# Four-layer graph neural network over 100,000 nodes and 50,000 edges

A Trainium2 kernel in raw Bass, and a series of changes to it. Each change is traced through the code, then its result is given.

Node features live in SBUF as `x` and `h`, 784 nodes to a partition, and each layer normalises `x` into `h` in seven chunks and stores `h` to the DRAM tensor `table`. The edge stage of a layer walks 55 groups of eight slots: SP loads records into a ring of four `rec` buffers, and Pool gathers the rows of `table` that they name into `rows[k]` by indirect DMA. Vector, Scalar and Tensor engines turn these rows into messages, PE multiplies `spread` by `at_lo` into `psK`, and the Vector engine's `run` carries sums from tile to tile before SP stores them to a scan tensor. After the fourth edge layer an update stage works through the chunks, adds `h` and the step to `x`, and stores the output. Order between engines comes from hand-placed semaphores; in the edge stage most awaited counts are computed from layer and group.

## The inputs

The reference program's inputs, by name, type and shape:

~~~text
x: float32 [100000, 16]
src: int32 [50000]
dst: int32 [50000]
edge_attr_2: float32 [50000, 2]
edge_attr_8: float32 [50000, 8]
edge_weight: float32 [50000]
node_vec1: float32 [100000, 1]
L0_gnn_weight: float32 [16]
L0_gnn_self_loop_weight: float32 []
L1_gnn_weight: float32 [4, 4, 16, 16]
L2_gnn_ln_g_n: float32 [16]
L2_gnn_ln_b_n: float32 [16]
L2_gnn_We_n: float32 [8, 128]
L2_gnn_be_n: float32 [128]
L2_gnn_Wr_n: float32 [16, 8]
L2_gnn_b_n: float32 [8]
L2_gnn_ln_g_r: float32 [16]
L2_gnn_ln_b_r: float32 [16]
L2_gnn_We_r: float32 [8, 128]
L2_gnn_be_r: float32 [128]
L2_gnn_Wr_r: float32 [16, 8]
L2_gnn_b_r: float32 [8]
L3_gnn_W_msg_tp: float32 [16, 8, 16]
L3_gnn_W_msg_lin: float32 [16, 16]
L3_gnn_W_upd_tp: float32 [16, 16, 16]
L3_gnn_W_upd_lin: float32 [16, 16]
~~~

## The kernel

This version passes the check below. Parts that the changes do not touch are left out, as marked.

~~~python
import concourse.bass as bass
from concourse import mybir
from contextlib import ExitStack
P = 128
N, E, D = 100000, 50000, 16
COLS = 784
NPAD = P * COLS
BC = 16
NB = COLS // BC
BW = BC * D
ROWS = 3
JB = 17
NBS = ROWS * JB
JW = JB * 28
CH = 112
NCH = COLS // CH
CW = CH * D
PER = CH // BC
FULL = N // COLS
LAST = N - FULL * COLS
WIDE = FULL // 16 * 16
ET = E // P
REST = E - ET * P
EC = 392
VS, GS = 14, 28
NAT = ET + 1
T = 440
G = 8
GROUPS = T // G
RING = 4
FD, FS = 21, 13
D_EW, D_SRC, D_LO, D_HI, D_REV, D_FWD = 0, 1, 2, 3, 4, 12
S_FWD, S_UV, S_DST, S_LO, S_HI = 0, 8, 10, 11, 12
T2 = 8
A9 = T2 + 1
HALF = 8
ZW = T
EPS = 1e-5
class Steps:
    def __init__(self, eng, sem):
        self.eng, self.sem, self.k = eng, sem, 0
    def did(self, instruction):
        self.k += 1
        instruction.then_inc(self.sem, 1)
    def settle(self):
        self.eng.wait_ge(self.sem, self.k)
def build_gnn(nc, x_in, src_in, dst_in, attr2_in, attr8_in, attr8_rev_in, ew_in, w0_in, slw_in, w1_in,
              g_n_in, b_n_in, We_n_in, be_n_in, Wr_n_in, bias_n_in,
# ... lines 49 to 51 left out
    ALU, ACT, AX = mybir.AluOpType, mybir.ActivationFunctionType, mybir.AxisListType
    NORM_MSG = float((D * T2) ** -0.5)
    NORM_UPD = float((D * D) ** -0.5)
    NORM_LIN = float(D ** -0.5)
    ctx = ExitStack()
    with ctx:
        def sb(name, shape, dt=f32):
            return ctx.enter_context(nc.sbuf_tensor(name, shape, dt))
        def sem(name):
            return ctx.enter_context(nc.semaphore(name))
        table = nc.dram_tensor("table", (NPAD, D), f32)
        rec_by = [nc.dram_tensor("edges_by_dst", (P * T, FD), f32),
                  nc.dram_tensor("edges_by_src", (P * T, FS), f32)]
        scan = [nc.dram_tensor(f"scan{s}", (P, T * BW), f32) for s in range(2)]
        scan_by_column = nc.dram_tensor("scan_by_column", (P, T * BW), f32)
# ... lines 67 to 101 left out
        def stage(words, dt=f32):
            nonlocal at
            at += words
            ap = x[:, at - words:at]
            return ap.bitcast(dt) if dt != f32 else ap
        ids = [stage(EC, i32), stage(EC, i32)]
        ew_s = stage(EC)
        a2_s, a8_s, r8_s = stage(EC * 2), stage(EC * T2), stage(EC * T2)
        ki = [stage(EC, i32) for _ in range(6)]
        OH = h[:, 0:NBS * EC // 2].bitcast(bf16).rearrange("p (j u) -> p j u", j=NBS)
        JG = NBS * GS
        before_g, value = work[:, 0:JG], work[:, JG:2 * JG]
        wa = 4 * JG
        tiny = [work[:, wa + 64 * i:wa + 64 * i + NBS] for i in range(4)]
        tiny_i = work[:, wa + 256:wa + 256 + NBS].bitcast(i32)
        posf = [work[:, wa + 320 + 32 * i:wa + 320 + 32 * i + GS] for i in range(2)]
        posi = [work[:, wa + 384 + 32 * i:wa + 384 + 32 * i + GS].bitcast(i32) for i in range(6)]
        first128 = work[:, wa + 600:wa + 600 + P]
        first_col = work[:, wa + 728:wa + 729]
        onesf = work[:, wa + 730:wa + 730 + P]
        zeros = work[:, wa + 860:wa + 860 + ZW]
        iotaT = work[:, wa + 1310:wa + 1310 + T]
        hitT = work[:, wa + 1760:wa + 1760 + T]
        keyb = [work[:, wa + 2210 + 196 * s:wa + 2406 + 196 * s].bitcast(bf16) for s in range(2)]
        at_lo = [work[:, i * 1024:(i + 1) * 1024] for i in range(2)]
        spread = [work[:, 2048 + i * G * BW:2048 + (i + 1) * G * BW] for i in range(2)]
        tin = [work[:, i * CW:(i + 1) * CW] for i in range(2)]
        sq = [work[:, (2 + i) * CW:(3 + i) * CW] for i in range(2)]
        nat_at = 0
        def late(words):
            nonlocal nat_at
            nat_at += words
            return natD[:, nat_at - words:nat_at]
        W1 = late(2048)
        W2 = [late(576), late(576)]
        W3 = late(1024)
        Wroot = [late(P), late(P)]
# ... lines 139 to 145 left out
        W4 = W1
        uA = prod[:, 0:CW]
        assert nat_at <= NAT * FD, nat_at
        sq2 = work[:, 7168:7168 + CW]
        small2 = natS[:, 4096:4096 + 4 * CH]
        outer, outerT = prod[:, 1024:1536], prod[:, 1536:2048]
        wide = [natS[:, i * 1024:(i + 1) * 1024] for i in range(4)]
        sums_in = [work[:, i * 2048:(i + 1) * 2048] for i in range(2)]
        siluT, tC = work[:, 4096:4096 + CW], work[:, 4096 + CW:4096 + 2 * CW]
        tD = natD[:, 2048:2048 + CW]
        halves = [prod[:, i * 512:(i + 1) * 512] for i in range(4)]
        in_natS = [natS[:, i * 2048:(i + 1) * 2048] for i in range(2)]
        accs = [[prod, work[:, 6144:8192]], in_natS, in_natS, [work[:, 7168:9216], in_natS[1]]]
        psK = ctx.enter_context(nc.psum_tensor("psK", [P, 2048], f32))
        psX = ctx.enter_context(nc.psum_tensor("psX", [P, 2048], f32))
# ... lines 161 to 191 left out
        stored = sem("stored")
        dve_step = sem("dve_step")
        names = ("taken", "outer", "bandT", "bandS", "prod", "used", "preact", "silu", "hats", "hatsraw",
                 "abs", "lo", "spread", "summed", "run")
        lacks = [("outer", "bandT", "bandS", "prod", "used", "preact", "silu", "hats", "hatsraw"),
                 ("taken", "preact", "silu"),
                 ("taken", "outer", "preact", "silu", "hats", "hatsraw"),
                 ("taken", "outer", "hats", "hatsraw")]
        ed = [{n: sem(f"e{l}_{n}") for n in names if n not in lacks[l]} for l in range(4)]
        gath = [sem(f"gath{k}") for k in range(RING)]
        rec_in = [sem(f"rec{k}") for k in range(RING)]
        run_out = [sem(f"out{p}") for p in range(2)]
        nnames = ("load0", "load1", "scaled", "mixed", "relu", "took", "center", "square", "varsum", "sdev", "norm",
                  "floor", "center2", "square2", "varsum2", "store")
        lacks = [("load0", "load1", "scaled", "mixed", "relu", "took", "floor", "center2", "square2", "varsum2"),
                 ("floor", "center2", "square2", "varsum2"), ("scaled", "mixed", "varsum"),
                 ("scaled", "mixed", "relu", "floor", "center2", "square2", "varsum2")]
        nd = [{n: sem(f"n{l}_{n}") for n in nnames if n not in lacks[l]} for l in range(4)]
        unames = ("load0", "load1", "filled", "emptied", "prod", "used", "half", "preact", "silu", "resid", "done")
        up = {n: sem(f"u_{n}") for n in unames}
        root_s = {n: sem(f"r_{n}") for n in ("rows", "rowsS", "sums", "added")}
        def v3(ap, f=D):
            return ap.rearrange("p (u f) -> p u f", f=f)
        def node_rows(t):
            return t.ap().rearrange("(p c) f -> p (c f)", p=P)
        def slots(s):
            return rec_by[s].ap().rearrange("(p t) f -> p (t f)", p=P)
        def at_chunk(t, c):
            return t[:, c * CW:(c + 1) * CW]
        FIELDS = [FD, FS]
        ORDER = [0, 1, 0, 1]
        LO, HI, ROW = [D_LO, S_LO], [D_HI, S_HI], [D_SRC, S_DST]
        def field(l, k, f, n=1):
            F = FIELDS[ORDER[l]]
            return v3(rec[k][:, 0:G * F], F)[:, :, f:f + n]
        def turns(g, n):
            return g // n + 1
        def past(l, k, n):
            return l * ((GROUPS - k + n - 1) // n)
        def fetched(l, g):
            return 16 * (past(l, g % RING, RING) + turns(g, RING))
        def gathered(l, g):
            return 16 * G * (past(l, g % RING, RING) + turns(g, RING))
        def kept_runs(l, g):
            return 16 * (past(l, g % 2, 2) + turns(g, 2))
        MASKS = 12
        CLEARED = 12
        IDS = 16 * 4
        ATTRS = 16 * 8
        SMALL = 16 * 2
        WEIGHTS = 16 * (2 + 8 * 13)
        LATE = 16 * 9
        NATIVE = 16 * NAT
        def last_run(c):
            return max(GROUPS - 2, (T - 1 - (NB - PER * (c + 1))) // G)
        TWOS = COLS // 8 - GROUPS
        def root_block(g):
            return (2 * g, 2) if g < TWOS else (g + TWOS, 1)
        QUADS = CH // 4
        DEEP = 4
        LAG = DEEP - 1
        PARTS = [(0, 4), (4, 3), (7, 4), (11, 3)]
        def bank_S(c, j):
            return 8 * c + j
        def bank_U(c, j):
            return 8 * c + 4 + j
        def products(q):
            return (wide[q % DEEP].rearrange("p (u k i) -> p u k i", k=D, i=D),
                    halves[q % DEEP].rearrange("p (u k i) -> p u k i", k=D, i=D // 2))
        block = ctx.enter_context(nc.Block())
        @block.sync
        def _(sp):
            def load(o, i, signal):
                sp.dma_start(o, i).then_inc(signal, 16)
            sp.wait_ge(cleared, CLEARED)
            with nc.allow_non_contiguous_dma(reason="the last column of edges and small weights"):
# ... lines 268 to 275 left out
                def empty(s):
                    sp.dma_start(slots(s).rearrange("p (k w) -> p k w", w=ZW),
                                 zeros[:, None, :].to_broadcast([P, FIELDS[s] * T // ZW, ZW]))\
                        .then_inc(zeroed[s], 16)
# ... lines 280 to 305 left out
                for l in range(4):
                    s, e = ORDER[l], ed[l]
                    F = FIELDS[s]
                    def fetch(g):
                        sp.dma_start(rec[g % RING][:, 0:G * F], slots(s)[:, g * (G * F):(g + 1) * (G * F)])\
                            .then_inc(rec_in[g % RING], 16)
                    def keep_run(g):
                        sp.wait_ge(e["run"], G * g + G)
                        to = scan_by_column if l == 3 else scan[l % 2]
                        sp.dma_start(to.ap()[:, g * (G * BW):(g + 1) * (G * BW)], accs[l][g % 2])\
                            .then_inc(run_out[g % 2], 16)
                    if l < 2:
                        sp.wait_ge(placed[l], NATIVE)
# ... lines 319 to 330 left out
                    def runs_out(g):
                        for q in (g - 1, g):
                            sp.wait_ge(run_out[q % 2], kept_runs(l, q))
                    def block_sums(c):
                        if l < 3:
# ... lines 336 to 347 left out
                    for g in range(GROUPS - RING - 1, GROUPS - 1):
                        keep_run(g)
                    sp.wait_ge(e["summed"], GROUPS * G)
                    for c in range(NCH):
                        if c == 1:
# ... lines 353 to 358 left out
        def _(pool):
            pool.memset(ident[:, :], 0.0).then_inc(masks, 1)
            pool.memset(lower[:, :], 1.0).then_inc(masks, 1)
            pool.memset(rowmask[:, :], 1.0).then_inc(masks, 1)
            pool.memset(padmask[:, :], 1.0).then_inc(masks, 1)
            pool.memset(allones[:, :], 1.0).then_inc(masks, 1)
            pool.iota(iota1[:, :], pattern=[[1, P]], base=1, channel_multiplier=0,
                      allow_small_or_imprecise_dtypes=True).then_inc(masks, 1)
            pool.iota(iotaT, pattern=[[1, T]], base=0, channel_multiplier=0,
                      allow_small_or_imprecise_dtypes=True).then_inc(masks, 1)
            pool.wait_ge(masks, 4)
            pool.affine_select(out=ident[:, :], in_=ident[:, :], compare_op=ALU.not_equal, fill=1.0, base=0,
                               pattern=[[-1, P]], channel_multiplier=1).then_inc(masks, 1)
# ... lines 372 to 375 left out
            pool.affine_select(out=rowmask[:, :], in_=rowmask[:, :], compare_op=ALU.is_ge, fill=0.0, base=0,
                               pattern=[[-D, 8]], channel_multiplier=1).then_inc(masks, 1)
            pool.wait_ge(masks, MASKS - 1)
            pool.affine_select(out=rowmask[:, :], in_=rowmask[:, :], compare_op=ALU.is_ge, fill=0.0, base=D - 1,
                               pattern=[[D, 8]], channel_multiplier=-1).then_inc(masks, 1)
            def place(s):
                F, nat = FIELDS[s], (natD, natS)[s]
                pool.wait_ge(zeroed[s], 16)
                pool.wait_ge(copied, 6)
                for v in range(VS):
                    pool.wait_ge(places[s], v + 1)
                    for u in range(v * GS, min(v * GS + GS, NAT)):
                        n = REST if u == ET else P
                        pool.indirect_dma_start(
                            out=rec_by[s].ap(), out_offset=bass.IndirectOffsetOnAxis(ap=pos[s][0:n, u:u + 1], axis=0),
                            in_=nat[0:n, u * F:(u + 1) * F], in_offset=None).then_inc(placed[s], 16)
            place(0)
            for l in range(4):
                e = ed[l]
                used = e[("taken", "outer", "bandT", "bandT")[l]]
                F, f = FIELDS[ORDER[l]], ROW[ORDER[l]]
                pool.wait_ge(nd[l]["store"], 16 * NCH)
                for g in range(GROUPS):
                    k = g % RING
                    pool.wait_ge(rec_in[k], fetched(l, g))
                    if g >= RING:
                        pool.wait_ge(used, g - RING + 1)
                    for u in range(G):
                        pool.indirect_dma_start(
                            out=rows[k][:, u * D:(u + 1) * D], out_offset=None, in_=table.ap(),
                            in_offset=bass.IndirectOffsetOnAxis(
                                ap=rec[k][:, u * F + f:u * F + f + 1].bitcast(i32), axis=0))\
                            .then_inc(gath[k], 16)
                if l == 0:
                    place(1)
            def finish(c):
                xs = x[:, bass.ds(c * CW, CW)]
                pool.wait_ge(up["emptied"], bank_U(c, 3) + 1)
                pool.wait_ge(up["resid"], c + 1)
                nc.gpsimd.tensor_tensor(xs, xs, tC, ALU.add).then_inc(up["done"], 1)
            def update(c, first):
                xs = x[:, bass.ds(c * CW, CW)]
                for q in range(QUADS):
                    if q == 17 and not first:
                        finish(c - 1)
                    if q == 21:
                        nc.gpsimd.tensor_tensor(xs, xs, h[:, bass.ds(c * CW, CW)], ALU.add).then_inc(up["resid"], 1)
                    w, hf = products(q)
                    pool.wait_ge(up["used"], c * QUADS + (q + 1))
                    nc.gpsimd.tensor_tensor(hf, w[:, :, :, 0:8], w[:, :, :, 8:16], ALU.add).then_inc(up["half"], 1)
            update(0, True)
            for c in range(1, NCH):
                update(c, False)
        @block.tensor
        def _(pe):
            pe.wait_ge(masks, MASKS)
# ... lines 432 to 450 left out
            for l in range(4):
# ... lines 452 to 461 left out
                def sums_of(q, tiles):
                    par = q % 2
                    for t in tiles:
                        o = t * BW
                        lo = at_lo[par][:, t * P:(t + 1) * P]
                        if l == 3:
                            for half in range(2):
                                k = nc.tensor.matmul(psK[:, o + half * P:o + (half + 1) * P],
                                                     spread[par][:, o + half * P:o + (half + 1) * P], lo,
                                                     start=True, stop=True)
                        else:
                            k = nc.tensor.matmul(psK[:, o:o + BW], lo, spread[par][:, o:o + BW], start=True, stop=True)
                        k.then_inc(e["summed"], 1)
                def sums(q, half):
                    if half == 0:
                        pe.wait_ge(e["spread"], q + 1)
                        pe.wait_ge(e["lo"], q + 1)
                    if q:
                        pe.wait_ge(e["run"], q * G + (4 * half + 4 - G))
                    sums_of(q, range(4 * half, 4 * half + 4))
                def late_product(g, m):
                    s, row, high, w = parts[m]
                    if g == 1:
                        pe.wait_ge(e["used"], m + 1)
                    elif g > 1:
                        pe.wait_ge(e["run"], (g - 2) * G + 2 * (m - 1))
                    nc.tensor.matmul(psK[:, (m - 2) * 512:(m - 2) * 512 + w.shape[1]],
                                     featT[row:row + high, s * P:(s + 1) * P], w[row:row + high, :],
                                     start=True, stop=True).then_inc(e["prod"], 1)
                def upper_sums(g):
                    pe.wait_ge(e["spread"], g)
                    pe.wait_ge(e["lo"], g)
                    if g > 1:
                        pe.wait_ge(e["run"], (g - 1) * G)
                    sums_of(g - 1, range(4, 8))
                def lower_sums(g):
                    for b in range(2):
                        pe.wait_ge(e["used"], g * n + 3 + b)
                        sums_of(g - 1, (2 * b, 2 * b + 1))
                def product(g, m):
                    s, row, high, w = parts[m]
                    if g:
                        pe.wait_ge(e["used"], (g - 1) * n + (m + 1))
                    nc.tensor.matmul(psP[m % 2][:, 0:w.shape[1]], featT[row:row + high, s * P:(s + 1) * P],
                                     w[row:row + high, :],
                                     start=True, stop=True).then_inc(e["prod"], 1)
                def root_rows(g):
                    pe.wait_ge(root_s["rows"], g + 1)
                    for b in range(root_block(g)[1]):
                        nc.tensor.transpose(psT[:, 256 + b * P:256 + (b + 1) * P], rootH[:, b * P:(b + 1) * P],
                                            ident[:, :])
                def root_products(g):
                    pe.wait_ge(root_s["rowsS"], g + 1)
                    if g:
                        pe.wait_ge(root_s["added"], g)
                    for b in range(root_block(g)[1]):
                        for s in range(2):
                            kk = nc.tensor.matmul(psR[:, b * P:(b + 1) * P],
# ... lines 520 to 522 left out
                def outer_products(g):
                    pe.wait_ge(e["outer"], g + 1)
                    for m in range(4):
                        a = nc.tensor.transpose(psT[:, m * P:(m + 1) * P], outer[:, m * P:(m + 1) * P], ident[:, :])
                    a.then_inc(e["bandT"], 1)
                    pe.wait_ge(e["bandS"], g + 1)
                    if g:
                        pe.wait_ge(e["used"], g)
                    for m in range(4):
                        a = nc.tensor.matmul(psP[0][:, m * P:(m + 1) * P], outerT[:, m * P:(m + 1) * P], W1[:, 0:P],
                                             start=True, stop=True)
                    a.then_inc(e["prod"], 1)
                for g in range(GROUPS):
                    k = g % RING
                    if l == 1:
                        outer_products(g)
                    elif l:
                        pe.wait_ge(gath[k], gathered(l, g))
                        if l == 2:
                            root_rows(g)
                        nc.tensor.transpose(psT[:, (k % 2) * P:(k % 2 + 1) * P], rows[k][:, :], ident[:, :])\
                            .then_inc(e["bandT"], 1)
                        pe.wait_ge(e["bandS"], g + 1)
                        for m in range(2):
                            product(g, m)
                    if l == 2:
                        for m in range(2, 4):
# ... lines 550 to 554 left out
                    elif g:
                        for half in range(2):
                            sums(g - 1, half)
                sums(GROUPS - 1, 0)
                sums(GROUPS - 1, 1)
                if l == 1:
                    pe.wait_ge(late_in, LATE)
# ... lines 562 to 564 left out
            def next_bank(n):
                if n >= 4:
                    pe.wait_ge(up["emptied"], n - 3)
                return (n % 4) * 512
            def silu_rows(c, j):
                pe.wait_ge(up["silu"], 2 * c + (1 + j // 2))
                o = next_bank(bank_S(c, j))
                b0, nb = PARTS[j]
                for b in range(nb):
                    k = nc.tensor.transpose(psK[:, o + b * P:o + (b + 1) * P], tC[:, (b0 + b) * P:(b0 + b + 1) * P],
                                            ident[:, :])
                k.then_inc(up["filled"], 1)
            def step_update(c, j):
                o = next_bank(bank_U(c, j))
                b0, nb = PARTS[j]
                for b in range(nb):
                    k = nc.tensor.matmul(psK[:, o + b * P:o + (b + 1) * P],
                                         siluT[:, (b0 + b) * P:(b0 + b + 1) * P], Wfin, start=True, stop=True)
                k.then_inc(up["filled"], 1)
            def step(c, first):
                for q in range(QUADS):
                    if not first:
# ... lines 587 to 608 left out
        def _(act):
            S = nc.scalar
# ... lines 611 to 619 left out
            def square(n, c, which=""):
                act.wait_ge(n["center" + which], c + 1)
                S.activation(sq2 if which else sq[c % 2], at_chunk(h, c), ACT.Square).then_inc(n["square" + which], 1)
            def root(n, c):
                act.wait_ge(n["varsum"], c + 1)
                S.activation(sdevs[c % 2], var, ACT.Sqrt, bias=eps[:, :], scale=1.0 / D).then_inc(n["sdev"], 1)
            def store(n, c):
                act.wait_ge(n["norm"], c + 1)
                act.dma_start(at_chunk(node_rows(table), c), at_chunk(h, c)).then_inc(n["store"], 16)
            def nodes(l):
                n = nd[l]
                def scaled(c):
                    if c:
                        act.wait_ge(n["took"], c)
                    S.activation(mixb, at_chunk(h, c), ACT.Copy, scale=slw1[:, :]).then_inc(n["scaled"], 1)
                def relu(c):
                    act.wait_ge(n["mixed"], c + 1)
                    S.activation(mixb, mixb, ACT.Relu).then_inc(n["relu"], 1)
                def odd_sums(c):
                    for q in (last_run(c) - 1, last_run(c)):
                        act.wait_ge(run_out[q % 2], kept_runs(0, q))
                    if c >= 2:
                        act.wait_ge(n["mixed"], c - 1)
                    for j in range(0, PER):
                        t = act.value_load(last[0][0:1, bass.ds(j + c * PER, 1)], min_val=0, max_val=T - 1)
                        act.dma_start(tin[1][:, bass.ds(j * BW, BW)], scan[0].ap()[:, bass.ds(t * BW, BW)])\
                            .then_inc(n["load1"], 16)
                if l == 2:
                    def root2(c):
                        act.wait_ge(n["varsum2"], c + 1)
                        S.activation(sdev2, total2, ACT.Sqrt).then_inc(n["sdev"], 1)
# ... lines 651 to 663 left out
                if l == 1:
                    act.wait_ge(ed[0]["run"], GROUPS * G)
                    scaled(0)
                    act.wait_ge(ed[0]["summed"], GROUPS * G)
                    odd_sums(1)
                for c in range(NCH + 1):
# ... lines 670 to 681 left out
            def edges(l):
# ... lines 683 to 694 left out
                def partition_of(g):
                    to = at_lo[g % 2]
                    act.wait_ge(rec_in[g % RING], fetched(l, g))
                    if g >= 2:
                        act.wait_ge(e["summed"], (g - 1) * G)
                    for t in range(G):
                        a = S.activation(to[:, t * P:(t + 1) * P], iota1[:, :], ACT.Abs,
# ... lines 702 to 705 left out
                def root_rows(g):
                    o, nb = root_block(g)
                    S.activation(rootH[:, 0:nb * P], h[:, o * P:(o + nb) * P], ACT.Copy).then_inc(root_s["rows"], 1)
                def features(g):
                    act.wait_ge(e["bandT"], g + 1)
# ... lines 711 to 767 left out
            HW = CW // 2
            def emptied(n, out, j, scale=1.0):
                act.wait_ge(up["filled"], n + 1)
                b0, nb = PARTS[j]
                o = (n % 4) * 512
                return S.activation(out[:, b0 * P:(b0 + nb) * P], psK[:, o:o + nb * P], ACT.Copy, scale=scale)\
                    .then_inc(up["emptied"], 1)
            def silu(c, half):
                act.wait_ge(up["preact"], 2 * c + (half + 1))
                S.activation(tC[:, half * HW:(half + 1) * HW], tD[:, half * HW:(half + 1) * HW], ACT.Silu,
                             scale=NORM_UPD).then_inc(up["silu"], 1)
            def move(c, j):
                emptied(bank_S(c, j), siluT, j)
            def take_update(c, j):
                emptied(bank_U(c, j), tC, j, NORM_LIN)
            def store_out(c):
                for a, b in ((0, WIDE), (WIDE, FULL)):
                    act.dma_start(out[a * COLS:b * COLS, :].rearrange("(p c) f -> p (c f)", c=COLS)
                                  [:, bass.ds(c * CW, CW)], x[a:b, bass.ds(c * CW, CW)]).then_inc(stored, 16)
            def step(c, first):
                if not first:
                    move(c - 1, 0)
# ... lines 790 to 795 left out
                if not first:
                    act.wait_ge(up["done"], c)
                silu(c, 0)
                if not first:
                    store_out(c - 1)
            for g in (GROUPS - 2, GROUPS - 1):
                act.wait_ge(run_out[g % 2], kept_runs(3, g))
            step(0, True)
            for c in range(1, NCH):
# ... lines 805 to 809 left out
            move(NCH - 1, 3)
            act.wait_ge(up["done"], NCH)
            store_out(NCH - 1)
            act.dma_start(out[FULL * COLS:N, :].rearrange("(p c) f -> p (c f)", p=1),
# ... lines 814 to 816 left out
        def _(dve):
            V = nc.vector
            own = Steps(dve, dve_step)
            def clear(t, value=0.0):
                V.memset(t, value).then_inc(cleared, 1)
# ... lines 822 to 837 left out
            def bc(ap, f=D):
                return ap[:, :, None].to_broadcast([P, ap.shape[1], f])
# ... lines 840 to 859 left out
            def sort(s):
# ... lines 861 to 871 left out
                A, B, C, I = tiny
# ... lines 873 to 875 left out
                def b4(t):
                    return t.rearrange("p (b j) -> p b j", b=ROWS)
# ... lines 878 to 930 left out
            def load_wait(n, c):
                dve.wait_ge(n[f"load{c % 2}"], 16 * PER * (c // 2 + 1))
            def mean_of(t, m):
                own.did(V.tensor_reduce(m, v3(t), AX.X, ALU.add))
            def center(t, m, c, done):
                V.scalar_tensor_tensor(v3(at_chunk(h, c)), bc(m), -1.0 / D, v3(t), ALU.mult, ALU.add).then_inc(done, 1)
            def nodes(l):
                n = nd[l]
                if l == 2:
                    return nodes_twice(n)
                def mix(c):
                    load_wait(n, c)
                    dve.wait_ge(n["scaled"], c + 1)
                    V.tensor_tensor(mixb, mixb, tin[c % 2], ALU.add).then_inc(n["mixed"], 1)
                if l == 0:
                    dve.wait_ge(x_in_sem, 16 * 4)
                for c in range(NCH + 1):
                    if c < NCH:
# ... lines 949 to 955 left out
                        if l == 3:
                            load_wait(n, c)
                            V.tensor_tensor(xs, xs, tin[c % 2], ALU.add).then_inc(n["took"], 1)
                            dve.wait_ge(n["took"], c + 1)
                        mean_of(xs, means[c % 2])
                    if c:
                        dve.wait_ge(n["square"], c)
                        V.tensor_reduce(var, v3(sq[(c - 1) % 2]), AX.X, ALU.add).then_inc(n["varsum"], 1)
                    if c < NCH:
                        own.settle()
                        center(xs, means[c % 2], c, n["center"])
                    if c:
# ... lines 968 to 970 left out
                        own.settle()
                        V.scalar_tensor_tensor(v3(hs), v3(hs), 0.0, bc(sdev), ALU.max, ALU.mult).then_inc(n["norm"], 1)
            def nodes_twice(n):
                for c in range(NCH + 2):
                    if c < NCH:
                        xs = at_chunk(x, c)
                        load_wait(n, c)
                        V.tensor_tensor(xs, xs, tin[c % 2], ALU.add).then_inc(n["took"], 1)
                        dve.wait_ge(n["took"], c + 1)
                        mean_of(xs, means[c % 2])
# ... lines 981 to 1001 left out
                    if c >= 2:
# ... lines 1003 to 1005 left out
                        own.settle()
                        V.tensor_tensor(v3(hs), v3(hs), bc(sdev2), ALU.mult).then_inc(n["norm"], 1)
            def edges(l):
                s, e = ORDER[l], ed[l]
                acc = accs[l]
                def columns(g):
                    dve.wait_ge(rec_in[g % RING], fetched(l, g))
                    own.did(V.tensor_tensor(v3(at_hi[g % 2][:, :], BC), iota16[:, None, :].to_broadcast([P, G, BC]),
                                            field(l, g % RING, HI[s]).to_broadcast([P, G, BC]), ALU.is_equal))
                def spread_out(g):
                    par = g % 2
                    V.tensor_tensor(spread[par].rearrange("p (u c f) -> p u c f", c=BC, f=D),
                                    v3(at_hi[par][:, :], BC)[:, :, :, None].to_broadcast([P, G, BC, D]),
                                    v3(raw[par])[:, :, None, :].to_broadcast([P, G, BC, D]), ALU.mult)\
                        .then_inc(e["spread"], 1)
                def run(q):
                    par = q % 2
                    for t in range(G):
                        if l == 2:
                            if t == 0:
                                dve.wait_ge(e["summed"], q * G + G)
                        elif t % 4 == 0:
                            dve.wait_ge(e["summed"], q * G + (t + 4))
                        if t == 0 and q >= 2:
                            dve.wait_ge(run_out[par], kept_runs(l, q - 2))
                        if t or q:
                            dve.wait_ge(e["run"], q * G + t)
                        was = acc[par][:, (t - 1) * BW:t * BW] if t else acc[1 - par][:, (G - 1) * BW:G * BW]
                        V.scalar_tensor_tensor(acc[par][:, t * BW:(t + 1) * BW], was,
                                               keep[s][:, q * G + t:q * G + t + 1], psK[:, t * BW:(t + 1) * BW],
                                               ALU.mult, ALU.add).then_inc(e["run"], 1)
                def hat_of(k, coordinate):
                    return hats[k % 2][:, :].rearrange("p (u c n) -> p u c n", c=2, n=4)[:, :, coordinate, :]
                def outer_rows(g):
                    k = g % RING
                    dve.wait_ge(e["hats"], g + 1)
                    dve.wait_ge(gath[k], gathered(l, g))
                    V.tensor_tensor(outer.rearrange("p (u b i) -> p u b i", b=4, i=D),
                                    v3(rows[k][:, :])[:, :, None, :].to_broadcast([P, G, 4, D]),
                                    hat_of(k, 1)[:, :, :, None].to_broadcast([P, G, 4, D]), ALU.mult)\
                        .then_inc(e["outer"], 1)
                def messages(g):
                    k, par = g % RING, g % 2
                    if l == 0:
                        dve.wait_ge(gath[k], gathered(l, g))
                        V.tensor_tensor(v3(raw[par]), v3(rows[k][:, :]),
                                        field(l, k, D_EW).to_broadcast([P, G, D]), ALU.mult).then_inc(e["taken"], 1)
                        columns(g)
                        dve.wait_ge(e["taken"], g + 1)
                        own.did(V.tensor_tensor(v3(raw[par]), v3(raw[par]),
                                                w0[:, None, :].to_broadcast([P, G, D]), ALU.mult))
                    elif l == 1:
                        columns(g)
                        dve.wait_ge(e["prod"], g + 1)
                        V.tensor_tensor(prod[:, 0:512].rearrange("p (u o a) -> p u o a", o=D, a=4),
                                        psP[0].rearrange("p (u o a) -> p u o a", o=D, a=4),
                                        hat_of(k, 0)[:, :, None, :].to_broadcast([P, G, D, 4]), ALU.mult)\
                            .then_inc(e["used"], 1)
                        dve.wait_ge(e["used"], g + 1)
                        own.did(V.tensor_reduce(v3(raw[par]), prod[:, 0:512].rearrange("p (u o a) -> p u o a", o=D, a=4),
                                                AX.X, ALU.add))
                        if g + 1 < GROUPS:
                            outer_rows(g + 1)
                    elif l == 2:
                        columns(g)
                        for m in range(4):
                            side, q = m // 2, m % 2
                            dve.wait_ge(e["prod"], g * 4 + (m + 1))
                            at = field(l, k, D_REV if side else D_FWD, A9)[:, 4 * q:4 * q + 4, None, :]
                            V.tensor_tensor(prod[:, m * 288:(m + 1) * 288]
                                            .rearrange("p (u o t) -> p u o t", o=HALF, t=A9),
                                            product_at[m][:, 0:288].rearrange("p (u o t) -> p u o t", o=HALF, t=A9),
                                            at.to_broadcast([P, 4, HALF, A9]), ALU.mult).then_inc(e["used"], 1)
                        dve.wait_ge(e["used"], g * 4 + 4)
                        dve.wait_ge(root_s["sums"], g + 1)
                        for side in range(2):
                            own.did(V.tensor_reduce(v3(raw[par])[:, :, side * HALF:(side + 1) * HALF],
                                                    prod[:, side * 576:(side + 1) * 576]
                                                    .rearrange("p (u o t) -> p u o t", o=HALF, t=A9), AX.X, ALU.add))
                    else:
                        columns(g)
                        for m in range(2):
                            dve.wait_ge(e["prod"], g * 2 + (m + 1))
                            V.tensor_tensor(prod[:, m * 512:(m + 1) * 512].rearrange("p (u h j) -> p u h j", h=D, j=T2),
                                            psP[m % 2].rearrange("p (u h j) -> p u h j", h=D, j=T2),
                                            field(l, k, S_FWD, T2)[:, 4 * m:4 * m + 4, None, :]
                                            .to_broadcast([P, 4, D, T2]), ALU.mult).then_inc(e["used"], 1)
                        dve.wait_ge(e["used"], g * 2 + 2)
                        V.tensor_reduce(v3(basis), prod[:, 0:1024].rearrange("p (u h j) -> p u h j", h=D, j=T2),
                                        AX.X, ALU.add).then_inc(e["preact"], 1)
                def root(g):
                    o, nb = root_block(g)
                    xs = x[:, o * P:(o + nb) * P]
                    dve.wait_ge(root_s["sums"], g + 1)
                    V.tensor_tensor(xs, xs, psR[:, 0:nb * P], ALU.add).then_inc(root_s["added"], 1)
                    dve.wait_ge(root_s["added"], g + 1)
                    V.tensor_tensor(v3(xs), v3(xs), bias16[:, None, :].to_broadcast([P, nb * 8, D]), ALU.add)
                if l == 1:
                    dve.wait_ge(placed[1], NATIVE)
                own.did(V.memset(acc[1][:, (G - 1) * BW:G * BW], 0.0))
                own.settle()
                if l == 1:
                    outer_rows(0)
                for g in range(GROUPS):
                    messages(g)
                    if l == 3:
                        if g:
                            run(g - 1)
                        dve.wait_ge(e["silu"], g + 1)
                    own.settle()
                    spread_out(g)
                    if l != 3 and g:
                        run(g - 1)
                    if l == 2:
                        root(g)
                run(GROUPS - 1)
            dve.wait_ge(masks, MASKS)
            own.did(V.tensor_scalar(iota16[:, :], iota1[:, 0:BC], -1.0, None, ALU.add))
# ... lines 1124 to 1141 left out
                    k.then_inc(w4_ready, 1)
                edges(l)
            def halved(c, q):
                dve.wait_ge(up["half"], c * QUADS + (q + 1))
                k = V.tensor_reduce(v3(tD[:, 64 * q:64 * q + 64]), products(q)[1], AX.X, ALU.add)
                if (q + 1) % (QUADS // 2) == 0:
                    k.then_inc(up["preact"], 1)
            def update(c, first):
                for q in range(QUADS):
                    dve.wait_ge(up["prod"], c * QUADS + (q + 1))
                    V.tensor_tensor(products(q)[0], psQ[q % 2].rearrange("p (u k i) -> p u k i", k=D, i=D),
                                    v3(h[:, bass.ds(c * CW + 64 * q, 64)])[:, :, None, :].to_broadcast([P, 4, D, D]),
                                    ALU.mult).then_inc(up["used"], 1)
                    if q >= LAG:
                        if q == LAG and not first:
                            dve.wait_ge(up["silu"], 2 * c - 1)
                        if q == LAG + QUADS // 2 and not first:
                            dve.wait_ge(up["silu"], 2 * c)
                        halved(c, q - LAG)
                    elif not first:
                        halved(c - 1, QUADS + q - LAG)
            update(0, True)
            for c in range(1, NCH):
                update(c, False)
            for q in range(QUADS - LAG, QUADS):
                halved(NCH - 1, q)
            dve.wait_ge(up["resid"], NCH)
            for j, (b0, nb) in enumerate(PARTS):
                n = bank_U(NCH - 1, j)
                dve.wait_ge(up["filled"], n + 1)
                xs = x[:, (NCH - 1) * CW + b0 * P:(NCH - 1) * CW + (b0 + nb) * P]
                o = (n % 4) * 512
                k = V.scalar_tensor_tensor(xs, psK[:, o:o + nb * P], NORM_LIN, xs, ALU.mult, ALU.add)
            k.then_inc(up["done"], 1)
_INS = ["x", "src", "dst", "edge_attr_2", "edge_attr_8", "edge_attr_8_reversed", "edge_weight", "L0_gnn_weight",
        "L0_gnn_self_loop_weight", "L1_gnn_weight", "L2_gnn_ln_g_n", "L2_gnn_ln_b_n", "L2_gnn_We_n",
# ... lines 1178 to 1180 left out
def kernel(**inputs):
# ... lines 1182 to 1188 left out
    for name in _INS:
        a = _np.ascontiguousarray(inputs[name])
        a = a.reshape(a.shape or (1,))
        arrays[f"in_{name}_dram"] = a
        args.append(nc.dram_tensor(f"in_{name}_dram", a.shape, _mybir.dt.from_np(a.dtype), kind="ExternalInput").ap())
    out = nc.dram_tensor("out_0_dram", (N, D), _mybir.dt.float32, kind="ExternalOutput").ap()
# ... lines 1195 to 1198 left out
~~~

## The check

Each version is built for the chip and then run in the instruction-level simulator with its race detector on. The run must end, and the outputs must be finite and agree with the reference within bounds. A version can fail by a data race (a PSUM bank conflict among them), a semaphore race, a deadlock, NaN or inf, wrong values, a read of memory that it has not written, or a refusal by the build. The simulator fills memory that was never written with NaN and refuses most reads of bytes that still belong to an earlier tile.

## Change 1, to the kernel above

~~~diff
--- before.py
+++ after.py
@@ -198,7 +198,7 @@
                  ("taken", "outer", "preact", "silu", "hats", "hatsraw"),
                  ("taken", "outer", "hats", "hatsraw")]
         ed = [{n: sem(f"e{l}_{n}") for n in names if n not in lacks[l]} for l in range(4)]
-        gath = [sem(f"gath{k}") for k in range(RING)]
+        gath = [sem(f"gath_of_parity{p}") for p in range(2)]
         rec_in = [sem(f"rec{k}") for k in range(RING)]
         run_out = [sem(f"out{p}") for p in range(2)]
         nnames = ("load0", "load1", "scaled", "mixed", "relu", "took", "center", "square", "varsum", "sdev", "norm",
@@ -230,8 +230,11 @@
             return l * ((GROUPS - k + n - 1) // n)
         def fetched(l, g):
             return 16 * (past(l, g % RING, RING) + turns(g, RING))
-        def gathered(l, g):
-            return 16 * G * (past(l, g % RING, RING) + turns(g, RING))
+        def gathered(l, g, done=G):
+            return 16 * ((l * GROUPS + g) * (G // 2) + done // 2)
+        def wait_rows(eng, l, g):
+            eng.wait_ge(gath[0], gathered(l, g))
+            eng.wait_ge(gath[1], gathered(l, g))
         def kept_runs(l, g):
             return 16 * (past(l, g % 2, 2) + turns(g, 2))
         MASKS = 12
@@ -401,11 +404,13 @@
                     if g >= RING:
                         pool.wait_ge(used, g - RING + 1)
                     for u in range(G):
+                        if l or g or u >= 2:
+                            pool.wait_ge(gath[u % 2], gathered(l, g, u - u % 2))
                         pool.indirect_dma_start(
                             out=rows[k][:, u * D:(u + 1) * D], out_offset=None, in_=table.ap(),
                             in_offset=bass.IndirectOffsetOnAxis(
                                 ap=rec[k][:, u * F + f:u * F + f + 1].bitcast(i32), axis=0))\
-                            .then_inc(gath[k], 16)
+                            .then_inc(gath[u % 2], 16)
                 if l == 0:
                     place(1)
             def finish(c):
@@ -537,7 +542,7 @@
                     if l == 1:
                         outer_products(g)
                     elif l:
-                        pe.wait_ge(gath[k], gathered(l, g))
+                        wait_rows(pe, l, g)
                         if l == 2:
                             root_rows(g)
                         nc.tensor.transpose(psT[:, (k % 2) * P:(k % 2 + 1) * P], rows[k][:, :], ident[:, :])\
@@ -1039,7 +1044,7 @@
                 def outer_rows(g):
                     k = g % RING
                     dve.wait_ge(e["hats"], g + 1)
-                    dve.wait_ge(gath[k], gathered(l, g))
+                    wait_rows(dve, l, g)
                     V.tensor_tensor(outer.rearrange("p (u b i) -> p u b i", b=4, i=D),
                                     v3(rows[k][:, :])[:, :, None, :].to_broadcast([P, G, 4, D]),
                                     hat_of(k, 1)[:, :, :, None].to_broadcast([P, G, 4, D]), ALU.mult)\
@@ -1047,7 +1052,7 @@
                 def messages(g):
                     k, par = g % RING, g % 2
                     if l == 0:
-                        dve.wait_ge(gath[k], gathered(l, g))
+                        wait_rows(dve, l, g)
                         V.tensor_tensor(v3(raw[par]), v3(rows[k][:, :]),
                                         field(l, k, D_EW).to_broadcast([P, G, D]), ALU.mult).then_inc(e["taken"], 1)
                         columns(g)
@@ -1106,9 +1111,16 @@
                 own.settle()
                 if l == 1:
                     outer_rows(0)
+                def residual(g):
+                    o, nb = root_block(g)
+                    xs, hs = [t[:, o * P:(o + nb) * P] for t in (x, h)]
+                    k = V.tensor_tensor(xs, xs, hs, ALU.add)
+                    if g == GROUPS - 1:
+                        k.then_inc(up["resid"], 1)
                 for g in range(GROUPS):
                     messages(g)
                     if l == 3:
+                        residual(g)
                         if g:
                             run(g - 1)
                         dve.wait_ge(e["silu"], g + 1)
@@ -1148,6 +1160,8 @@
                     k.then_inc(up["preact"], 1)
             def update(c, first):
                 for q in range(QUADS):
+                    if first and q == 2:
+                        dve.wait_ge(run_out[1], kept_runs(3, GROUPS - 2))
                     dve.wait_ge(up["prod"], c * QUADS + (q + 1))
                     V.tensor_tensor(products(q)[0], psQ[q % 2].rearrange("p (u k i) -> p u k i", k=D, i=D),
                                     v3(h[:, bass.ds(c * CW + 64 * q, 64)])[:, :, None, :].to_broadcast([P, 4, D, D]),
@@ -1165,7 +1179,6 @@
                 update(c, False)
             for q in range(QUADS - LAG, QUADS):
                 halved(NCH - 1, q)
-            dve.wait_ge(up["resid"], NCH)
             for j, (b0, nb) in enumerate(PARTS):
                 n = bank_U(NCH - 1, j)
                 dve.wait_ge(up["filled"], n + 1)
~~~

The change counts gathers on two semaphores by parity of u, and adds residual(g), a Vector addition of h to x in the last edge layer. Two things are to be checked: whether every column of x receives h exactly once over residual(g) and the Pool engine's update, and whether the counts in wait_rows imply that all eight gathers of group g have landed.

`TWOS` is 784 // 8 - 55 = 43, so `root_block(g)` gives groups 0 to 42 two blocks each, 0 to 85, and groups 43 to 54 one each, 86 to 97. That is 98 blocks of 128 columns, all 12544 columns of `x`, so `residual(g)` alone adds `h` once everywhere. Pool's `update` keeps `nc.gpsimd.tensor_tensor(xs, xs, h[:, bass.ds(c * CW, CW)], ALU.add)` at `q == 21`. Seven chunks of 1792 columns are the same 12544. Every column receives `h` twice, and `store_out` writes out the doubled term.

`up["resid"]` now gets 1 + 7 increments, so each wait for `c + 1` is met and nothing stops.

Each parity takes four gathers of 16 per group, so through group g it holds 16 * 4 * (l * 55 + g + 1), exactly `gathered(l, g)`. Each gather first waits for all earlier ones of its parity, so both counts in `wait_rows` mean eight landed gathers. The rows are right; the output values are wrong.

Verdict: it gives wrong values.

Result: the version gave wrong values.

~~~text
output 0 (100000, 16): relative error 2.857e-01 (under 2e-2 is asked for); farthest at (61368, 8): 20.341989517211914 for 16.73167610168457
~~~

## Change 2, to the kernel above

~~~diff
--- before.py
+++ after.py
@@ -198,7 +198,7 @@
                  ("taken", "outer", "preact", "silu", "hats", "hatsraw"),
                  ("taken", "outer", "hats", "hatsraw")]
         ed = [{n: sem(f"e{l}_{n}") for n in names if n not in lacks[l]} for l in range(4)]
-        gath = [sem(f"gath{k}") for k in range(RING)]
+        gath = [sem(f"gath_of_parity{p}") for p in range(2)]
         rec_in = [sem(f"rec{k}") for k in range(RING)]
         run_out = [sem(f"out{p}") for p in range(2)]
         nnames = ("load0", "load1", "scaled", "mixed", "relu", "took", "center", "square", "varsum", "sdev", "norm",
@@ -230,8 +230,11 @@
             return l * ((GROUPS - k + n - 1) // n)
         def fetched(l, g):
             return 16 * (past(l, g % RING, RING) + turns(g, RING))
-        def gathered(l, g):
-            return 16 * G * (past(l, g % RING, RING) + turns(g, RING))
+        def gathered(l, g, done=G):
+            return 16 * ((l * GROUPS + g) * (G // 2) + done // 2)
+        def wait_rows(eng, l, g):
+            eng.wait_ge(gath[0], gathered(l, g))
+            eng.wait_ge(gath[1], gathered(l, g))
         def kept_runs(l, g):
             return 16 * (past(l, g % 2, 2) + turns(g, 2))
         MASKS = 12
@@ -401,25 +404,25 @@
                     if g >= RING:
                         pool.wait_ge(used, g - RING + 1)
                     for u in range(G):
+                        if l or g or u >= 2:
+                            pool.wait_ge(gath[u % 2], gathered(l, g, u - u % 2))
                         pool.indirect_dma_start(
                             out=rows[k][:, u * D:(u + 1) * D], out_offset=None, in_=table.ap(),
                             in_offset=bass.IndirectOffsetOnAxis(
                                 ap=rec[k][:, u * F + f:u * F + f + 1].bitcast(i32), axis=0))\
-                            .then_inc(gath[k], 16)
+                            .then_inc(gath[u % 2], 16)
                 if l == 0:
                     place(1)
             def finish(c):
                 xs = x[:, bass.ds(c * CW, CW)]
                 pool.wait_ge(up["emptied"], bank_U(c, 3) + 1)
-                pool.wait_ge(up["resid"], c + 1)
+                if c == 0:
+                    pool.wait_ge(up["resid"], 1)
                 nc.gpsimd.tensor_tensor(xs, xs, tC, ALU.add).then_inc(up["done"], 1)
             def update(c, first):
-                xs = x[:, bass.ds(c * CW, CW)]
                 for q in range(QUADS):
                     if q == 17 and not first:
                         finish(c - 1)
-                    if q == 21:
-                        nc.gpsimd.tensor_tensor(xs, xs, h[:, bass.ds(c * CW, CW)], ALU.add).then_inc(up["resid"], 1)
                     w, hf = products(q)
                     pool.wait_ge(up["used"], c * QUADS + (q + 1))
                     nc.gpsimd.tensor_tensor(hf, w[:, :, :, 0:8], w[:, :, :, 8:16], ALU.add).then_inc(up["half"], 1)
@@ -471,7 +474,8 @@
                                                      start=True, stop=True)
                         else:
                             k = nc.tensor.matmul(psK[:, o:o + BW], lo, spread[par][:, o:o + BW], start=True, stop=True)
-                        k.then_inc(e["summed"], 1)
+                        if t % 4 == 3:
+                            k.then_inc(e["summed"], 1)
                 def sums(q, half):
                     if half == 0:
                         pe.wait_ge(e["spread"], q + 1)
@@ -537,7 +541,7 @@
                     if l == 1:
                         outer_products(g)
                     elif l:
-                        pe.wait_ge(gath[k], gathered(l, g))
+                        wait_rows(pe, l, g)
                         if l == 2:
                             root_rows(g)
                         nc.tensor.transpose(psT[:, (k % 2) * P:(k % 2 + 1) * P], rows[k][:, :], ident[:, :])\
@@ -1039,7 +1043,7 @@
                 def outer_rows(g):
                     k = g % RING
                     dve.wait_ge(e["hats"], g + 1)
-                    dve.wait_ge(gath[k], gathered(l, g))
+                    wait_rows(dve, l, g)
                     V.tensor_tensor(outer.rearrange("p (u b i) -> p u b i", b=4, i=D),
                                     v3(rows[k][:, :])[:, :, None, :].to_broadcast([P, G, 4, D]),
                                     hat_of(k, 1)[:, :, :, None].to_broadcast([P, G, 4, D]), ALU.mult)\
@@ -1047,7 +1051,7 @@
                 def messages(g):
                     k, par = g % RING, g % 2
                     if l == 0:
-                        dve.wait_ge(gath[k], gathered(l, g))
+                        wait_rows(dve, l, g)
                         V.tensor_tensor(v3(raw[par]), v3(rows[k][:, :]),
                                         field(l, k, D_EW).to_broadcast([P, G, D]), ALU.mult).then_inc(e["taken"], 1)
                         columns(g)
~~~

The change counts gathers by parity, removes the Pool engine's addition of h to x with its resid increments, and increments summed once per four tiles. Two things are to be checked: whether every wait on summed names a count that the remaining increments reach, and whether h is still added to x and the remaining waits on up["resid"] are met.

A run has eight tiles, and `if t % 4 == 3:` leaves two increments of `e["summed"]` per run, at `t = 3` and `t = 7`. In layer 0 DVE's `run(0)` still uses `dve.wait_ge(e["summed"], q * G + (t + 4))`, which asks for 4 at `t = 0`. PE executes `sums(0, 0)` and `sums(0, 1)` with no wait on `run`, since `q` is 0, and `summed` stands at 2. Its next step, `sums(1, 0)`, must wait before its first matmul for `e["run"]` >= 8 + (4 - 8) = 4. Those four increments come from `run(0)`, whose first addition is the one held at 4. DVE needs PE and PE needs DVE: the circle is closed. SP's `keep_run(0)`, waiting for `run` >= 8, and ACT's `partition_of(2)`, waiting for `summed` >= 8, park behind it.

The diff also deletes Pool's addition of `h` with its `.then_inc(up["resid"], 1)` and puts nothing in its place, while `finish(0)` still asks for 1 and DVE for `NCH` = 7. That second fault belongs to the update stage, after all four edge layers, so the circle in layer 0 is met first.

Verdict: it deadlocks.

Result: the version deadlocked.

~~~text
DeadlockException: Deadlock detected!
simulate(): machine quiescent with 50 timeline(s) still parked — deadlock:
  core 0 I-14249: parked on DeviceAcquire { device: Engine { engine: PE, component: WAIT_STAGE }, role: OTHER, parts: DeviceParts { mask: 65535, mode: 0 } }
  core 0 I-14249: parked on SemWait { wait: SyncWait { sync_type: semaphore, id: 131, ant_name: Some("e0_run"), wait_mode: sem_ge_imm, wait_value: Some(4), wait_reg: None }, receive_overhead_ns: 29 }
  core 0 I-14250: parked on DeviceAcquire { device: Engine { engine: PE, component: WAIT_STAGE }, role: OTHER, parts: DeviceParts { mask: 65535, mode: 0 } }
  core 0 I-14251: parked on DeviceAcquire { device: Engine { engine: PE, component: WAIT_STAGE }, role: OTHER, parts: DeviceParts { mask: 65535, mode: 0 } }
[cut]
~~~

## Change 3, to the kernel above

~~~diff
--- before.py
+++ after.py
@@ -230,8 +230,11 @@
             return l * ((GROUPS - k + n - 1) // n)
         def fetched(l, g):
             return 16 * (past(l, g % RING, RING) + turns(g, RING))
-        def gathered(l, g):
-            return 16 * G * (past(l, g % RING, RING) + turns(g, RING))
+        def gathered(l, g, done=G):
+            return 16 * ((l * GROUPS + g) * (G // 2) + done // 2)
+        def wait_rows(eng, l, g):
+            eng.wait_ge(gath[0], gathered(l, g))
+            eng.wait_ge(gath[1], gathered(l, g))
         def kept_runs(l, g):
             return 16 * (past(l, g % 2, 2) + turns(g, 2))
         MASKS = 12
@@ -401,11 +404,13 @@
                     if g >= RING:
                         pool.wait_ge(used, g - RING + 1)
                     for u in range(G):
+                        if l or g or u >= 2:
+                            pool.wait_ge(gath[u % 2], gathered(l, g, u - u % 2))
                         pool.indirect_dma_start(
                             out=rows[k][:, u * D:(u + 1) * D], out_offset=None, in_=table.ap(),
                             in_offset=bass.IndirectOffsetOnAxis(
                                 ap=rec[k][:, u * F + f:u * F + f + 1].bitcast(i32), axis=0))\
-                            .then_inc(gath[k], 16)
+                            .then_inc(gath[u % 2], 16)
                 if l == 0:
                     place(1)
             def finish(c):
@@ -537,7 +542,7 @@
                     if l == 1:
                         outer_products(g)
                     elif l:
-                        pe.wait_ge(gath[k], gathered(l, g))
+                        wait_rows(pe, l, g)
                         if l == 2:
                             root_rows(g)
                         nc.tensor.transpose(psT[:, (k % 2) * P:(k % 2 + 1) * P], rows[k][:, :], ident[:, :])\
@@ -1039,7 +1044,7 @@
                 def outer_rows(g):
                     k = g % RING
                     dve.wait_ge(e["hats"], g + 1)
-                    dve.wait_ge(gath[k], gathered(l, g))
+                    wait_rows(dve, l, g)
                     V.tensor_tensor(outer.rearrange("p (u b i) -> p u b i", b=4, i=D),
                                     v3(rows[k][:, :])[:, :, None, :].to_broadcast([P, G, 4, D]),
                                     hat_of(k, 1)[:, :, :, None].to_broadcast([P, G, 4, D]), ALU.mult)\
@@ -1047,7 +1052,7 @@
                 def messages(g):
                     k, par = g % RING, g % 2
                     if l == 0:
-                        dve.wait_ge(gath[k], gathered(l, g))
+                        wait_rows(dve, l, g)
                         V.tensor_tensor(v3(raw[par]), v3(rows[k][:, :]),
                                         field(l, k, D_EW).to_broadcast([P, G, D]), ALU.mult).then_inc(e["taken"], 1)
                         columns(g)
~~~

The change counts gathers on gath[0] and gath[1] by parity of u, makes each gather wait for earlier ones, and has consumers wait on both. Two things are to be checked: whether the wait before each gather leaves at most one gather in flight per semaphore, and whether gathered(l, g) on both semaphores matches the increments issued through group g in every layer.

A group has eight gathers, four per parity, each raising `gath[u % 2]` by 16. Before gather `u` Pool waits for `gathered(l, g, u - u % 2)` = 16 * ((l * 55 + g) * 4 + u // 2). That is everything issued earlier on the parity: four gathers from each earlier group and `u // 2` from this one. Only `u = 0` and `u = 1` of the very first group are exempt, where the count is 0. At most one gather is in flight per semaphore, so by the Trainium skill's page "DMA: Bandwidth & Descriptors" the full count means landed data. These waits ask only for gathers already issued, so Pool cannot block itself by them.

`wait_rows` asks both semaphores for 16 * ((l * 55 + g) * 4 + 4), the increments through group g. For layer 1, group 0 that is 3584: 3520 from layer 0 plus 64. `place(1)` between these layers counts on `placed[1]`. The next gather of a parity goes out only after Pool has seen that count, so its partial increments cannot stand in for a missing gather. Reuse of `rows[k]` stays behind unchanged waits: `pool.wait_ge(used, g - RING + 1)` within a layer and `pool.wait_ge(nd[l]["store"], 16 * NCH)` at the start of the next.

Verdict: it passes the check.

Result: the version passed the check.
